# A change to a kernel

A Trainium2 kernel in raw Bass. Each change is traced through the code before it is run; then its result is given, and at the end why.

## The inputs

From the reference program:

~~~python
kernel_name = 'mk_perceiver_d1_seqx_r4_7ed362'
~~~

The reference program's inputs, by name, type and shape:

~~~text
x: float32 [1, 256, 512]
ctx_2048: float32 [1, 4096, 512]
mask_BxSx4224_bf0: bool [1, 256, 1056]
L0_xattn_wq: float32 [512, 512]
L0_xattn_wk: float32 [512, 512]
L0_xattn_wv: float32 [512, 512]
L0_xattn_wo: float32 [512, 512]
L0_attn_Wqa: float32 [512, 192]
L0_attn_g_qa: float32 [192]
L0_attn_Wqb: float32 [192, 3072]
L0_attn_Wkva: float32 [512, 192]
L0_attn_g_kva: float32 [128]
L0_attn_Wkvb: float32 [128, 4096]
L0_attn_Wo: float32 [2048, 512]
L0_ffn_router_w: float32 [512, 32]
L0_ffn_router_bias: float32 [32]
L0_ffn_w_gate: float32 [32, 512, 256]
L0_ffn_w_up: float32 [32, 512, 256]
L0_ffn_w_down: float32 [32, 256, 512]
L0_ffn_sw_gate: float32 [512, 512]
L0_ffn_sw_up: float32 [512, 512]
L0_ffn_sw_down: float32 [512, 512]
~~~

## The kernel

This version passes the check below. Parts that the changes do not touch are left out, as marked.

~~~python
from contextlib import ExitStack
import numpy as np
import concourse.bass as bass
from concourse import mybir
F32 = mybir.dt.float32
F32R = mybir.dt.float32r
ALU = mybir.AluOpType
ACT = mybir.ActivationFunctionType
AX = mybir.AxisListType.X
P = 128
T = 256
D = 512
NC = D // P
CTX = 4096
NG = CTX // 512
KEYS = CTX + T
HEADS, NOPE, ROPE, VDIM = 16, 128, 64, 128
Q_RANK, KV_RANK = 192, 128
QB = Q_RANK - P
PAIRS = HEADS // 2
E, GROUPS, TOP_GROUPS, TOP, I = 32, 8, 4, 8, 256
PER = E // GROUPS
SHARED = 2
NE = E + SHARED
ROUTED_SCALE = 2.5
LN_EPS, RMS_EPS = 1e-5, 1e-6
XSCALE = 1.0 / float(np.sqrt(D))
MSCALE = float(NOPE + ROPE) ** -0.5
MASKED = -1e30
TAKEN = -3e38
T_WQ, T_WK, T_CT, T_WV, T_CN, T_WO, T_QKV, T_M = 0, 1, 2, 10, 11, 19, 20, 21
T_E = T_M + PAIRS
OFF = (0, 1280, 2304)
SLOT = 3072
X_SIZES = (1024, 1024)
Q_SIZES = (768, 768)
M_SIZES = (896, 1024)
# ... lines 38 to 52 stand in the diff
V_H = V_LN3 + 4
class Tile:
    def __init__(self, j, s):
        self.slot = s % 2
        self.loaded = (j + (s // 2 + 1)) * 16
        self.number = j * 2 + s
    def split(self, k):
        return self.number + 1 if k < 2 else self.number + (1 - T_E)
    def free(self, k):
        return self.number - 1 if k < 2 else self.number + (-1 - T_E)
def perceiver_layer(nc, x, small, wq, wk, wv, wo, ctx_t, ctx_n, w_qkv, w_rope, w_mla, w_exp, out):
    with ExitStack() as ctx:
        def sb(name, shape, dt=F32):
            return ctx.enter_context(nc.sbuf_tensor(name, shape, dt))
        def sem(name):
            return ctx.enter_context(nc.semaphore(name))
        bank = [ctx.enter_context(nc.psum_tensor(f"bank{b}", [P, 512], F32)) for b in range(8)]
        raw = sb("raw", [P, 2, SLOT])
        w_hi = sb("w_hi", [P, 2, SLOT], F32R)
        w_lo = sb("w_lo", [P, 2, SLOT], F32R)
        smalls = sb("smalls", [P, C_END])
        first_rows = sb("first_rows", [P, 2 * (D + P)])
        res = first_rows[:, :].rearrange("p (h n) -> p h n", h=2)[:, :, 0:D]
# ... lines 76 to 104 stand in the diff
        def op(at, *shape):
            v = operands[:, at:at + int(np.prod(shape))]
            names = "abc"[:len(shape)]
            if len(shape) == 1:
                return v
# ... lines 110 to 118 stand in the diff
        kvc_hi, kvc_lo = ckr_hi[:, 0, :], ckr_lo[:, 0, :]
        kr_hi, kr_lo = ckr_hi[:, 1, :], ckr_lo[:, 1, :]
        mqk_hi, mqk_lo = op(4608, 2, 2, T), op(5632, 2, 2, T)
        mq_hi, mq_lo = mqk_hi[:, :, 0, :], mqk_lo[:, :, 0, :]
        mk_hi, mk_lo = mqk_hi[:, :, 1, :], mqk_lo[:, :, 1, :]
        mv_hi, mv_lo = op(7168, 2, 2, T), op(8192, 2, 2, T)
        mpt_hi, mpt_lo = op(9216, 2, 512), op(10240, 2, 512)
# ... lines 126 to 132 stand in the diff
        qkv_row = row(2176, 768).rearrange("p (h n) -> p h n", h=2)
        qc_row = row(640, 512).rearrange("p (h n) -> p h n", h=2)
        kvc_row = row(1408, 256).rearrange("p (h n) -> p h n", h=2)
# ... lines 136 to 158 left out
        used = [sem(f"used{k}") for k in range(3)]
        bank_full = [sem(f"bank_full{b}") for b in range(8)]
        ev_hi = sem("ev_hi")
        ev_lo = sem("ev_lo")
# ... lines 163 to 166 left out
        power_set = sem("power_set")
        var_ready = sem("var_ready")
        rstd_ready = sem("rstd_ready")
# ... lines 170 to 178 stand in the diff
        last_rope = sem("last_rope")
        rows_ready = sem("rows_ready")
        m_bias_ready = sem("m_bias_ready")
# ... lines 182 to 200 left out
        def split_hi(act, t, k, sizes, first=False):
            act.wait_ge((loaded_b if k else loaded_a)[t.slot], t.loaded)
            if not first:
                act.wait_ge(used[k], t.free(k))
            at, n = OFF[k], sizes[k]
            act.copy(w_hi[:, t.slot, at:at + n], raw[:, t.slot, at:at + n]).then_inc(hi_split[k], 1)
        def split_lo(eng, t, k, sizes):
            eng.wait_ge(hi_split[k], t.split(k))
            at, n = OFF[k], sizes[k]
            eng.tensor_tensor(w_lo[:, t.slot, at:at + n], raw[:, t.slot, at:at + n],
                              w_hi[:, t.slot, at:at + n].bitcast(F32), ALU.subtract) \
               .then_inc(lo_split[k], 1)
# ... lines 213 to 226 left out
        def out_hi(act, b, full, hi, n, rows=slice(0, P), at=0, scale=1.0):
            act.wait_ge(bank_full[b], full)
            act.activation(hi, bank[b][rows, at:at + n], ACT.Copy, scale=scale).then_inc(ev_hi, 1)
        def out_lo(dve, b, number, hi, lo, n, rows=slice(0, P), at=0):
            dve.wait_ge(ev_hi, number)
            dve.tensor_tensor(lo, bank[b][rows, at:at + n], hi.bitcast(F32), ALU.subtract) \
               .then_inc(ev_lo, 1)
        def flat(v):
            return v.rearrange("p a b -> p (a b)")
        def half(h):
            return slice(h * P, h * P + P)
        def chunks(v, b, h, rows, at, n):
            return v[rows, at:at + n, half(h)], bank[b][rows, 0:n * P].rearrange("p (c n) -> p c n", c=n)
        def half_hi(act, b, full, hi, h, n, rows=slice(0, P), at=0):
# ... lines 241 to 243 left out
        def half_lo(dve, b, number, hi, lo, h, n, rows=slice(0, P), at=0):
# ... lines 245 to 248 left out
        def tokens_hi(act, b, full, hi, h):
            for k in range(2):
                half_hi(act, b + k, full, hi, h, 2, at=2 * k)
        def tokens_lo(dve, b, number, hi, lo, h):
            for k in range(2):
                half_lo(dve, b + k, number + k, hi, lo, h, 2, at=2 * k)
# ... lines 255 to 266 left out
        def rope_keys(eng, h):
# ... lines 268 to 276 left out
            both = [P, 2, ROPE]
            eng.tensor_tensor(kr_row[:, h, :].rearrange("p (d n) -> p d n", d=2),
                              kr_cos[h].unsqueeze(1).broadcast_to(both), kr_sin[h].unsqueeze(1).broadcast_to(both),
                              ALU.add).then_inc(kr_done, 1)
        block = ctx.enter_context(nc.Block())
        @block.sync
        def _(sp):
            def load(t, src, sizes, first=False):
                for part, k, at, n in ((loaded_a, 0, 0, sizes[0]), (loaded_b, 1, sizes[0], sum(sizes[1:]))):
                    if not first:
                        sp.wait_ge(lo_split[k], t.free(k))
                    sp.dma_start(raw[:, t.slot, OFF[k]:OFF[k] + n], src[:, at:at + n]).then_inc(part[t.slot], 16)
# ... lines 289 to 296 left out
            sp.dma_start(rope_raw, w_rope[:, :, :]).then_inc(rope_w_loaded, 16)
# ... lines 298 to 314 left out
            for k, (h, at, n) in enumerate(((0, 0, 512), (1, 0, 256), (1, 256, 256))):
                sp.wait_ge(res_done, 4 + 2 * NE - 1 + k)
                sp.dma_start(out[:, h, at:at + n], res[:, h, at:at + n]).then_inc(stored, 16)
            sp.wait_ge(stored, 48)
        @block.tensor
        def _(pe):
            def product(o, a, b, start, stop, told=None):
                ins = pe.matmul(o, a[0], b[0], start=start, stop=False)
                if told is not None:
# ... lines 324 to 331 stand in the diff
                pe.wait_ge(lo_split[k], t.split(k))
            def wcols(t, at, n, rows=P):
                return w_hi[0:rows, t.slot, at:at + n], w_lo[0:rows, t.slot, at:at + n]
            def x_chunk(t, c, at=0, n=512):
                return wcols(t, OFF[c // 2] + (c % 2) * 512 + at, n)
            def transpose_half(src, h, b, ready_sem, count, told=None):
                pe.wait_ge(ready_sem, count)
                for c in range(NC):
                    ins = pe.transpose(bank[b + c // 2][:, (c % 2) * P:(c % 2) * P + P],
                                       src[:, h, c * P:c * P + P], ident)
                    if told is not None and c == 0:
                        ins.then_inc(told, 1)
                    if c % 2:
                        ins.then_inc(bank_full[b + c // 2], 1)
            def project_t(t, first_bank, told=None, split=None):
                for m in range(NC):
                    b = first_bank + m // 2
                    for c in range(NC):
                        if m == 0 and c % 2 == 0:
                            ready(t, c // 2)
                            if split is not None:
                                pe.wait_ge(ev_lo, split + c // 2)
                        ins = product(bank[b][:, (m % 2) * T:(m % 2) * T + T], x_chunk(t, c, m * P, P),
                                      (xt_hi[:, c, :], xt_lo[:, c, :]), c == 0, c == NC - 1,
                                      told if m == c == 0 else None)
                        if m == NC - 1 and c == 1:
# ... lines 358 to 379 stand in the diff
            def project_q():
                for c in range(NC):
                    if c % 2:
                        ready(Tile(0, T_WQ), c // 2)
                    else:
                        pe.wait_ge(wq_lo_split, c // 2 + 1)
                        pe.wait_ge(ev_lo, V_LN1 + 2 + c // 2)
                    for m in range(NC):
# ... lines 388 to 390 left out
                        if c == 1 and m == NC - 1:
                            ins.then_inc(used[0], 1)
# ... lines 393 to 400 left out
            for h in range(2):
                transpose_half(xn, h, 4 * h, xn_ready, h + 1)
                for _ in range(2 + 2 * h):
                    zeros(7, True)
            project_q()
            project_t(Tile(0, T_WK), 4, told=used[1])
# ... lines 407 to 423 stand in the diff
            score_group(0, 1)
# ... lines 425 to 482 stand in the diff
                pe.wait_ge(qc_ready, 2 * (h + 1))
                for c in range(2):
                    ins = pe.transpose(bank[4 + 3 * h][:, c * P:c * P + P], qc_row[:, h, c * P:c * P + P], ident)
                ins.then_inc(bank_full[4 + 3 * h], 1)
            def transpose_kv(h):
                pe.wait_ge(rows_ready, h + 1)
                pe.transpose(bank[5 + h][:, 0:P], kvc_row[:, h, :], ident)
                ins = pe.transpose(bank[5 + h][:, P:2 * P], kr_row[:, h, :], ident)
                ins.then_inc(bank_full[5 + h], 1)
            def qkv_half(h, midway):
                t = Tile(0, T_QKV)
                for c in range(NC):
                    if c % 2 == 0:
                        pe.wait_ge(ev_lo, V_LN2 + 2 * h + c // 2)
# ... lines 497 to 500 left out
                    if h == 1 and c == 1:
                        ins.then_inc(used[0], 1)
# ... lines 503 to 521 left out
            pe.wait_ge(ev_lo, V_C)
# ... lines 523 to 526 left out
            pe.wait_ge(ev_lo, V_C + 1)
# ... lines 528 to 547 left out
            def rope_scores(told=None):
                for h, at, n in ((1, 0, T), (0, T, P)):
                    for a, b in ((qr_hi, kr_hi), (qr_hi, kr_lo), (qr_lo, kr_hi)):
                        for hd in range(2):
                            rows = slice(hd * ROPE, hd * ROPE + ROPE)
                            ins = pe.matmul(bank[2 + hd][:, at:at + n], a[rows, h, :], b[rows, 0:n],
                                            start=h == 1 and a is qr_hi and b is kr_hi, stop=False,
                                            skip_group_check=True)
# ... lines 556 to 590 left out
            def pair_step(j, s, first_out=False):
# ... lines 592 to 613 left out
                normed, rope = j * 8 + 4 * s, j * 2 + (s + 2)
# ... lines 615 to 649 left out
            last = Tile(0, T_M + PAIRS - 1)
            ring = (PAIRS - 1) % 2
            def score_last():
# ... lines 653 to 661 left out
                for d in range(2):
                    for a, b in ((qr_hi, kr_hi), (qr_hi, kr_lo), (qr_lo, kr_hi)):
                        for hd in range(2):
                            h = hd ^ d
                            rows = slice(hd * ROPE, hd * ROPE + ROPE)
# ... lines 667 to 799 left out
            def down_last():
                s = NE - 1
                t = Tile(0, T_E + s)
                pe.wait_ge(ev_lo, V_H + s)
                ready(t, 1)
                for h, b, at, n in ((0, 6, 0, 512), (1, 7, 0, 256), (1, 0, 256, 256)):
                    if b > 5:
                        pe.wait_ge(res_done, 2 * s + h + 1)
# ... lines 808 to 814 left out
        def _(act):
# ... lines 816 to 827 left out
            for b in range(2):
                out_hi(act, 4 + b, F45["k"], flat(k_hi[:, 2 * b:2 * b + 2, :]), 512)
            act.wait_ge(small_loaded, 16)
            act.copy(flat(rw_hi[:, :, :]), smalls[:, C_RW:C_RW + NC * E]).then_inc(consts_rounded, 1)
            act.wait_ge(rope_w_loaded, 16)
            for c in (slice(0, 2), slice(2, 4)):
                act.copy(rope_w[:, 0, c, :], rope_raw[:, c, :]).then_inc(rope_w_hi, 1)
            with act.Fori(0, NG // 2) as j:
# ... lines 836 to 880 stand in the diff
            tokens_hi(act, 4, F45["ln2"], xt_hi, 1)
            def compressed_q_hi(h):
                half_hi(act, 4 + 3 * h, (F67 if h else F45)["c"], qc_hi, h, 2)
            def compressed_kv_hi(h):
                half_hi(act, 5 + h, (F67 if h else F45)["c"], ckr_hi, h, 2)
            def rope_rows(h, g):
                b = h if g else 2 + h
                act.wait_ge(bank_full[b], (F01 if g else F23)["rope"])
                act.copy(q_raw[:, h, g * 512:g * 512 + 512], bank[b][:, :]).then_inc(q_raw_ready, 1)
# ... lines 890 to 902 left out
            def head_exps(j, s, hd):
                for i, (h, at, n) in enumerate(((1, 0, T), (0, T, P))):
# ... lines 905 to 907 left out
                    act.activation(p, p, ACT.Exp, bias=m_bias[:, k:k + 1], scale=-1.0,
                                   accum_out=m_sum[:, k:k + 1]).then_inc(m_exp, 1)
# ... lines 910 to 924 left out
            act.activation(qr_hi, bank[5][:, 0:T].rearrange("p (h n) -> p h n", h=2), ACT.Copy).then_inc(ev_hi, 1)
# ... lines 926 to 944 left out
            def last_exp(h, hd):
# ... lines 946 to 949 left out
                act.activation(p, p, ACT.Exp, bias=m_bias[:, k:k + 1], scale=-1.0,
                               accum_out=m_sum[:, k:k + 1]).then_inc(m_exp, 1)
# ... lines 952 to 1004 left out
        def _(dve):
            step = [0]
            def then(ins):
                step[0] += 1
                ins.then_inc(vec, 1)
                dve.wait_ge(vec, step[0])
# ... lines 1011 to 1017 left out
            def normalize(h, roots):
                dve.wait_ge(rstd_ready, roots)
                dve.tensor_scalar(xn[:, h, :], res[:, h, :], mean_var[:, h, 0:1], rstd[:, h:h + 1],
                                  ALU.subtract, ALU.mult).then_inc(xn_ready, 1)
            def add_to_residual(b, full, h, number):
                dve.wait_ge(bank_full[b + h], full)
                dve.tensor_tensor(res[:, h, :], bank[b + h][:, :], res[:, h, :], ALU.add) \
                   .then_inc(res_done, 1)
                dve.wait_ge(res_done, number)
# ... lines 1027 to 1043 left out
            for k in range(2):
                split_lo(dve, Tile(0, T_CT), k, X_SIZES)
            split_pair_lo(V_K, 4, k_hi, k_lo)
            dve.wait_ge(consts_rounded, 1)
            dve.tensor_tensor(flat(rw_lo[:, :, :]), smalls[:, C_RW:C_RW + NC * E],
                              flat(rw_hi[:, :, :]).bitcast(F32), ALU.subtract).then_inc(rw_split, 1)
            for k, c in enumerate((slice(0, 2), slice(2, 4))):
# ... lines 1051 to 1097 stand in the diff
                dve.tensor_scalar(xn[:, h, :], res[:, h, :], mean_var[:, h, 0:1], None, ALU.subtract) \
                   .then_inc(xn_ready, 1)
                dve.tensor_scalar(var_eps[:, h:h + 1], mean_var[:, h, 1:2], LN_EPS, None, ALU.add) \
                   .then_inc(var_ready, 1)
            def gained_q(h):
                dve.wait_ge(bank_full[2 + h], F23["qkv"])
                both = [P, 2, QB]
                dve.tensor_tensor(qc_row[:, h, 0:P], bank[2 + h][:, 0:P], smalls[:, C_GQ:C_GQ + P],
                                  ALU.mult).then_inc(qc_ready, 1)
                dve.tensor_tensor(qc_row[:, h, P:2 * P].rearrange("p (d n) -> p d n", d=2),
                                  bank[2 + h][:, P:Q_RANK].unsqueeze(1).broadcast_to(both),
                                  smalls[:, C_GQ + P:C_GQ + Q_RANK].unsqueeze(1).broadcast_to(both),
                                  ALU.mult).then_inc(qc_ready, 1)
# ... lines 1111 to 1122 left out
            def kv_rows(h):
                dve.wait_ge(rstd_ready, 5 + h)
                dve.wait_ge(kr_done, h + 1)
                dve.scalar_tensor_tensor(out=kvc_row[:, h, :], in0=qkv_row[:, h, Q_RANK:Q_RANK + KV_RANK],
                                         scalar=rstd[:, 3 + 2 * h:4 + 2 * h], in1=smalls[:, C_GKV:C_GKV + KV_RANK],
                                         op0=ALU.mult, op1=ALU.mult).then_inc(rows_ready, 1)
            def query_scales():
                roots = rstd[:, 2:6].rearrange("p (h k) -> p h k", k=2)[:, :, 0]
                then(dve.tensor_tensor(q_root[:, :], roots, rstd[:, 0:2], ALU.mult))
                dve.tensor_scalar(q_neg[:, :], q_root[:, :], -MSCALE, None, ALU.mult).then_inc(q_scale_ready, 1)
                dve.wait_ge(q_scale_ready, 1)
            def compressed_q_lo(h):
# ... lines 1135 to 1149 stand in the diff
            gained_q(0)
            scaled_rows(0)
            mean_square(0, 0)
# ... lines 1153 to 1170 left out
            def head_bias(j, s, hd):
                dve.wait_ge(bank_full[2 + hd], j * 4 + (F23["scores"] + 2 * s))
                for h, at, n in ((1, 0, T), (0, T, P)):
                    masked_scores(2 + hd, at, n, pair_probs[:, hd, at:at + n], h, 2 * hd + h)
            def head_normalize(j, s, hd):
                dve.wait_ge(m_exp, j * 8 + (4 * s + 2 * hd + 2))
                k = slice(2 * hd, 2 * hd + 2)
                dve.reciprocal(m_inv[:, k], m_sum[:, k]).then_inc(m_inv_ready, 1)
                dve.wait_ge(m_inv_ready, j * 4 + (2 * s + hd + 1))
                for h, at, n in ((1, 0, T), (0, T, P)):
                    v = pair_probs[:, hd, at:at + n]
                    dve.tensor_scalar(v, v, m_inv[:, 2 * hd + h:2 * hd + h + 1], None, ALU.mult).then_inc(m_norm, 1)
# ... lines 1183 to 1367 left out
            def last_add():
                s = NE - 1
                for h, b, full, at, n in ((0, 6, F6["moe"] + s // 2, 0, 512), (1, 7, F7["moe"] + s // 2, 0, 256),
                                          (1, 0, F01["moe"] + NE // 2, 256, 256)):
                    dve.wait_ge(bank_full[b], full)
                    dve.wait_ge(res_done, 3 + 2 * s + h)
                    dve.scalar_tensor_tensor(out=res[:, h, at:at + n], in0=bank[b][:, 0:n], scalar=weights[:, h, s:s + 1],
                                             in1=res[:, h, at:at + n], op0=ALU.mult, op1=ALU.add).then_inc(res_done, 1)
# ... lines 1376 to 1393 left out
        def _(pool):
            def root(n, at, cols):
                pool.wait_ge(var_ready, n)
                pool.tensor_tensor(rstd[:, at:at + cols], var_eps[:, at:at + cols], power[:, at:at + cols],
                                   ALU.pow).then_inc(rstd_ready, 1)
            pool.memset(zero_r.bitcast(F32)[:, :], 0.0).then_inc(zeroed, 1)
            pool.memset(power[:, :], -0.5).then_inc(power_set, 1)
# ... lines 1401 to 1406 stand in the diff
                root(3 + h, h, 1)
            pool.wait_ge(lo_split[1], Tile(0, T_QKV).split(1))
            split_lo(pool, Tile(0, T_M), 1, M_SIZES)
# ... lines 1410 to 1412 left out
            for pair in range(1, PAIRS):
# ... lines 1414 to 1417 left out
                else:
                    pool.wait_ge(bank_full[3], F23["pt"] + 2 * (pair - 2))
# ... lines 1420 to 1422 left out
def _rope_tables():
    half = np.arange(0, ROPE, 2, dtype=np.float32) / np.float32(ROPE)
# ... lines 1425 to 1431 left out
def kernel(**inputs):
# ... lines 1433 to 1435 left out
    rows = np.zeros((P, 2, D + P), np.float32)
# ... lines 1437 to 1441 left out
    for at, table in ((C_COS, cos), (C_SIN, sin)):
# ... lines 1443 to 1470 left out
        return np.stack(np.split(w, 2, axis=axis))
# ... lines 1472 to 1490 left out
~~~

## The check

Each version is built for the chip and then run in the instruction-level simulator with its race detector on. The run must end, and the outputs must be finite and agree with the reference within bounds. A version can fail by a data race, a semaphore race, a deadlock, NaN or inf, wrong values, a read of memory that it has not written, or a refusal by the build. The simulator fills memory that was never written with NaN and refuses most reads of bytes that still belong to an earlier tile.

## Change 1, to the kernel above

~~~diff
--- before.py
+++ after.py
@@ -38,15 +38,17 @@
 E_SIZES = (1280, 1024, 768)
 C_MASK, C_COS, C_SIN, C_RW, C_BIAS, C_GQ, C_GKV, C_TIE = 0, 256, 512, 768, 896, 960, 1152, 1280
 C_END = C_TIE + 2 * GROUPS * GROUPS
-F01 = dict(ln1=1, s_even=2, s_new=6, pt_even=7, ot=11, ln2=12, rope=13, y=14, ln3=15, h_t=16, moe=16)
-F23 = dict(q=1, s_odd=2, pt_new=6, pt_odd=7, ot=11, qkv=12, rope=13, scores=14, pt=15, ln3=30, moe=30)
+F01 = dict(ln1=1, s_even=2, ln2=8, rope=9, y=10, ln3=11, h_t=12, moe=12)
+F0 = dict(s_new=6, sums=7)
+F1 = dict(tops=6, top_all=7)
+F23 = dict(q=1, s_odd=2, o=6, qkv=7, rope=8, scores=9, pt=10, ln3=25, moe=25)
 F45 = dict(ln1=1, k=2, v=3, wo=4, ln2=5, c=6)
 F4 = dict(qk=7, o_last=15, rows=16, moe=17)
 F5 = dict(rope_t=7, o=8, o_last=15, rows=16, moe=17)
-F67 = dict(pv=1, c=2, rows=11)
+F67 = dict(o=1, c=2, rows=11)
 F6 = dict(v=3, router=12, moe=13)
 F7 = dict(qk=3, score=12, moe=13)
-V_LN1, V_Q, V_K, V_V, V_PT, V_OT, V_LN2, V_C, V_M0 = 1, 5, 7, 9, 11, 29, 33, 37, 41
+V_LN1, V_Q, V_K, V_P0, V_V, V_PN, V_P1, V_OT, V_LN2, V_C, V_M0 = 1, 5, 7, 9, 12, 14, 15, 22, 26, 30, 34
 V_MLA = V_M0 + 4
 PER_PAIR = 6
 V_LN3 = V_MLA + (PAIRS - 1) * PER_PAIR + 4
@@ -76,29 +78,25 @@
         ident = first_rows[:, D:D + P]
         zero_r = sb("zero_r", [P, P], F32R)
         xn = sb("xn", [P, 2, D])
+        var_eps = sb("var_eps", [P, 6])
+        power = sb("power", [P, 6])
+        rstd = sb("rstd", [P, 6])
+        top_row = sb("top_row", [P, 2])
+        row_sum = sb("row_sum", [P, 2])
+        weights = sb("weights", [P, 2, NE])
         xt_hi = sb("xt_hi", [P, NC, T], F32R)
         xt_lo = sb("xt_lo", [P, NC, T], F32R)
-        probs = sb("probs", [P, 2, 2, 512])
-        o_row = sb("o_row", [P, 2, D])
+        rope_raw = sb("rope_raw", [P, 4, 512])[:, :, :]
+        tops = sb("tops", [P, 4, T])
         rw_hi = sb("rw_hi", [P, NC, E], F32R)
         rw_lo = sb("rw_lo", [P, NC, E], F32R)
         stat = sb("stat", [P, 2, 6])
         mean_var = sb("mean_var", [P, 2, 2])
-        var_eps = sb("var_eps", [P, 6])
-        power = sb("power", [P, 6])
-        rstd = sb("rstd", [P, 6])
-        row_max = sb("row_max", [P, 2, NG + 1])
-        neg_max = sb("neg_max", [P, 2])
-        exp_bias = sb("exp_bias", [P, 2])
-        sums = sb("sums", [P, 2, NG + 1])
-        row_sum = sb("row_sum", [P, 2])
         row_inv = sb("row_inv", [P, 2])
         m_bias = sb("m_bias", [P, 4])
         m_sum = sb("m_sum", [P, 4])
         m_inv = sb("m_inv", [P, 4])
-        weights = sb("weights", [P, 2, NE])
         rope_w = sb("rope_w", [P, 2, 4, 512], F32R)
-        rope_raw = probs[:, :, :, :].rearrange("p a b n -> p (a b) n")
         q_neg = sb("q_neg", [P, 2])
         q_root = sb("q_root", [P, 2])
         operands = sb("operands", [P, 11776], F32R)
@@ -110,9 +108,10 @@
             return v.rearrange(f"p ({' '.join(names)}) -> p {' '.join(names)}",
                                **dict(zip(names[1:], shape[1:])))
         q_hi, q_lo = op(0, NC, T), op(1024, NC, T)
-        k_hi, k_lo = op(2048, NC, T), op(3072, NC, T)
-        v_hi, v_lo = op(4096, 2, D), op(5120, 2, D)
-        pt_hi, pt_lo = op(6144, 2, 2, 512), op(8192, 2, 2, 512)
+        k_hi, k_lo = op(2064, NC, T), op(3088, NC, T)
+        v_hi, v_lo = op(4112, 2, D), op(5136, 2, D)
+        pt_hi, pt_lo = op(6272, 2, 4, T), op(8320, 2, 4, T)
+        new_pt_hi, new_pt_lo = op(10368, 2, T), op(10880, 2, T)
         ot_hi, ot_lo = op(0, NC, T), op(1024, NC, T)
         qc_hi, qc_lo = op(2048, 2, T), op(2560, 2, T)
         ckr_hi, ckr_lo = op(3072, 2, T), op(3840, 2, T)
@@ -126,7 +125,13 @@
         qr_hi, qr_lo = mpt_hi[:, :, 384:512], mpt_lo[:, :, 384:512]
         mo_hi, mo_lo = op(6656, 2, T), op(11264, 2, T)
         h_hi, h_lo = op(0, 2, 512), op(1024, 2, 512)
-        scores = sb("scores", [P, 2, KEYS])
+        score_rows = sb("score_rows", [P, 2 * KEYS])
+        scores = score_rows[:, :].rearrange("p (h n) -> p h n", h=2)
+        def by_keys(at, n):
+            return score_rows[:, at:at + n * T].rearrange("p (k t) -> p k t", t=T)
+        new_keys = by_keys(CTX * 2, 2)
+        top_pair, top, top_all = tops[:, 0:2, :], tops[:, 2, :], tops[:, 3, :]
+        total_parts = xn[:, :, :].rearrange("p h (k t) -> p (h k) t", t=T)
         def row(at, n):
             return scores[:, 0, at:at + n]
         squares = row(1664, 320), row(2944, 320)
@@ -170,9 +175,14 @@
         xn_ready = sem("xn_ready")
         s_copied = sem("s_copied")
         s_max = sem("s_max")
-        bias_ready = sem("bias_ready")
+        top_ready = sem("top_ready")
+        top_row_ready = sem("top_row_ready")
+        top_shared = sem("top_shared")
+        lowered = sem("lowered")
+        lowered_late = sem("lowered_late")
         p_ready = sem("p_ready")
-        o_ready = sem("o_ready")
+        summed = sem("summed")
+        totals = sem("totals")
         res_done = sem("res_done")
         kr_part = sem("kr_part")
         kr_done = sem("kr_done")
@@ -324,8 +334,10 @@
                     ins.then_inc(told, 1)
                 pe.matmul(o, a[0], b[1], start=False, stop=False)
                 return pe.matmul(o, a[1], b[0], start=False, stop=stop)
-            def added(o, a, b, start, stop):
-                pe.matmul(o, a[0], b[0], start=start, stop=False, skip_group_check=True)
+            def added(o, a, b, start, stop, told=None):
+                ins = pe.matmul(o, a[0], b[0], start=start, stop=False, skip_group_check=True)
+                if told is not None:
+                    ins.then_inc(told, 1)
                 pe.matmul(o, a[0], b[1], start=False, stop=False, skip_group_check=True)
                 return pe.matmul(o, a[1], b[0], start=False, stop=stop, skip_group_check=True)
             def ready(t, k):
@@ -358,22 +370,6 @@
                             ins.then_inc(used[0], 1)
                     if m % 2:
                         ins.then_inc(bank_full[b], 1)
-            def project_rows(t, a_hi, a_lo, first_bank, width=512, told=None, split=None, midway=(None, None)):
-                for h in range(2):
-                    for c in range(NC):
-                        if split is not None and c % 2 == 0:
-                            pe.wait_ge(ev_lo, split + 2 * h + c // 2)
-                        if h == 0 and c % 2 == 0:
-                            ready(t, c // 2)
-                        w = wcols(t, OFF[c // 2] + (c % 2) * width, width)
-                        ins = product(bank[first_bank + h][:, 0:width],
-                                      (a_hi[:, c, half(h)], a_lo[:, c, half(h)]), w, c == 0, c == NC - 1,
-                                      told if h == c == 0 else None)
-                        if h == 1 and c == 1:
-                            ins.then_inc(used[0], 1)
-                        if c == 1 and midway[h] is not None:
-                            midway[h]()
-                    ins.then_inc(bank_full[first_bank + h], 1)
             def zeros(b, stop):
                 pe.matmul(bank[b][:, :].rearrange("p (a b) -> p a b", a=4), zero_r[:, :],
                           zero_r[:, :].unsqueeze(1).broadcast_to([P, 4, P]), start=True, stop=stop)
@@ -407,17 +403,18 @@
             pe.wait_ge(ev_lo, V_Q + 1)
             def score_group(j, s):
                 t = Tile(j, T_CT + s)
-                for h in range(2):
-                    b = 2 * (s % 2) + h
+                for pair in range(2):
+                    b = 2 * (s % 2) + pair
                     if not isinstance(j, int):
-                        pe.wait_ge(s_copied, j * 4 + (2 * s + h - 3))
+                        pe.wait_ge(s_copied, j * 4 + (2 * s + pair - 3))
                     for c in range(NC):
-                        if h == 0 and c % 2 == 0:
+                        if pair == 0 and c % 2 == 0:
                             ready(t, c // 2)
-                        ins = product(bank[b][:, :], (q_hi[:, c, half(h)], q_lo[:, c, half(h)]),
-                                      x_chunk(t, c), c == 0, c == NC - 1,
-                                      used[1] if h == c == 0 else None)
-                        if h == 1 and c == 1:
+                        for k in range(2):
+                            ins = added(bank[b][:, k * T:k * T + T], x_chunk(t, c, (2 * pair + k) * P, P),
+                                        (q_hi[:, c, :], q_lo[:, c, :]), c == k == 0, c == NC - 1,
+                                        used[1] if pair == c == k == 0 else None)
+                        if pair == 1 and c == 1:
                             ins.then_inc(used[0], 1)
                     ins.then_inc(bank_full[b], 1)
             score_group(0, 0)
@@ -425,58 +422,114 @@
             with pe.Fori(1, NG // 2) as j:
                 score_group(j, 0)
                 score_group(j, 1)
-            for h in range(2):
-                pe.wait_ge(s_copied, 2 * (NG - 2) + h + 1)
-                for c in range(NC):
-                    ins = product(bank[h][:, 0:T], (q_hi[:, c, half(h)], q_lo[:, c, half(h)]),
-                                  (k_hi[:, c, :], k_lo[:, c, :]), c == 0, c == NC - 1,
-                                  used[1] if h == c == 0 else None)
-                ins.then_inc(bank_full[h], 1)
-            project_rows(Tile(0, T_WV), xt_hi, xt_lo, 4)
-            def transpose_probs(ring, exps, blocks=4, told=None):
+            pe.wait_ge(s_copied, 2 * (NG - 2) + 1)
+            for c in range(NC):
+                for k in range(2):
+                    ins = added(bank[0][:, k * T:k * T + T], (k_hi[:, c, half(k)], k_lo[:, c, half(k)]),
+                                (q_hi[:, c, :], q_lo[:, c, :]), c == k == 0, c == NC - 1,
+                                used[1] if c == k == 0 else None)
+            ins.then_inc(bank_full[0], 1)
+            def transpose_tops():
+                pe.wait_ge(top_ready, 1)
                 for h in range(2):
-                    pe.wait_ge(p_ready, exps + (h + 1))
-                    for k in range(blocks):
-                        ins = pe.transpose(bank[2 * ring + h][:, k * P:k * P + P],
-                                           probs[:, ring, h, k * P:k * P + P], ident)
-                        if told is not None and h == k == 0:
-                            ins.then_inc(told, 1)
-                    ins.then_inc(bank_full[2 * ring + h], 1)
-            def times_values(ring, t, number, last=False, midway=None):
+                    ins = pe.transpose(bank[1][:, half(h)], top[:, half(h)], ident)
+                ins.then_inc(bank_full[1], 1)
+            def share_tops():
+                pe.wait_ge(top_row_ready, 1)
                 for h in range(2):
-                    pe.wait_ge(ev_lo, number + h)
+                    ins = pe.transpose(bank[1][:, T + h * P:T + h * P + P],
+                                       top_row[:, h:h + 1].broadcast_to([P, P]), ident)
+                ins.then_inc(bank_full[1], 1)
+            def project_values():
+                t = Tile(0, T_WV)
+                for h in range(2):
+                    for c in range(NC):
+                        if h == 0 and c % 2 == 0:
+                            ready(t, c // 2)
+                        ins = product(bank[4 + h][:, :], (xt_hi[:, c, half(h)], xt_lo[:, c, half(h)]),
+                                      x_chunk(t, c), c == 0, c == NC - 1)
+                        if h == 1 and c == 1:
+                            ins.then_inc(used[0], 1)
+                        if h == 0 and c == 1:
+                            transpose_tops()
+                    ins.then_inc(bank_full[4 + h], 1)
+                    if h == 0:
+                        share_tops()
+            project_values()
+            out_banks = 6, 7, 2, 3
+            def context_chunk(t, k, m):
+                return x_chunk(t, k, m * P, P)
+            def times_first():
+                t = Tile(0, T_CN)
+                for k in range(4):
+                    pe.wait_ge(ev_lo, V_P0 + min(k, 2))
+                    if k % 2 == 0:
+                        ready(t, k // 2)
+                    for m in range(NC):
+                        ins = product(bank[out_banks[m]][:, 0:T], context_chunk(t, k, m),
+                                      (pt_hi[:, 0, k, :], pt_lo[:, 0, k, :]), k == 0, False,
+                                      used[1] if k == m == 0 else None)
+                    if k == 1:
+                        ins.then_inc(used[0], 1)
+                ins.then_inc(used[1], 1)
+            def times_new():
+                pe.wait_ge(ev_lo, V_PN)
+                for k in range(2):
+                    for m in range(NC):
+                        product(bank[out_banks[m]][:, 0:T], (v_hi[:, k, m * P:m * P + P], v_lo[:, k, m * P:m * P + P]),
+                                (new_pt_hi[:, k, :], new_pt_lo[:, k, :]), False, False)
+            def times_context(j, s):
+                t = Tile(j, T_CN + s)
+                pe.wait_ge(ev_lo, j * 2 + (V_P1 + s - 1))
+                for k in range(4):
+                    if k % 2 == 0:
+                        ready(t, k // 2)
+                    for m in range(NC):
+                        ins = product(bank[out_banks[m]][:, 0:T], context_chunk(t, k, m),
+                                      (pt_hi[:, s % 2, k, :], pt_lo[:, s % 2, k, :]), False, False)
+                    if k == 1:
+                        ins.then_inc(used[0], 1)
+                ins.then_inc(used[1], 1)
+            def transpose_totals():
+                pe.wait_ge(totals, 2)
+                for h in range(2):
+                    ins = pe.transpose(bank[0][:, half(h)], total_parts[:, 0, half(h)], ident)
+                ins.then_inc(bank_full[0], 1)
+            def times_last():
+                s = NG - 1
+                t = Tile(0, T_CN + s)
+                pe.wait_ge(ev_lo, V_P1 + s - 1)
+                for m in range(NC):
+                    if m == NC - 1:
+                        transpose_totals()
                     for k in range(4):
-                        if h == 0 and k % 2 == 0:
+                        if m == 0 and k % 2 == 0:
                             ready(t, k // 2)
-                        ins = product(bank[6 + h][:, :], (pt_hi[:, ring, h, k * P:k * P + P],
-                                                          pt_lo[:, ring, h, k * P:k * P + P]),
-                                      x_chunk(t, k), False, last and k == 3)
-                        if h == 1 and k == 1:
+                        ins = product(bank[out_banks[m]][:, 0:T], context_chunk(t, k, m),
+                                      (pt_hi[:, s % 2, k, :], pt_lo[:, s % 2, k, :]), False, k == 3)
+                        if m == NC - 1 and k == 1:
                             ins.then_inc(used[0], 1)
-                            if midway is not None:
-                                midway()
-                    if last:
-                        ins.then_inc(bank_full[6 + h], 1)
-                if not last:
-                    ins.then_inc(used[1], 1)
-            transpose_probs(1, 0, blocks=2, told=used[1])
-            transpose_probs(0, 2)
-            for h in range(2):
-                pe.wait_ge(ev_lo, V_PT + h)
-                for k in range(2):
-                    product(bank[6 + h][:, :], (pt_hi[:, 1, h, k * P:k * P + P], pt_lo[:, 1, h, k * P:k * P + P]),
-                            (v_hi[:, k, :], v_lo[:, k, :]), k == 0, False)
+                    ins.then_inc(bank_full[out_banks[m]], 1)
+            times_first()
+            times_new()
             with pe.Fori(0, NG // 2 - 1) as j:
-                transpose_probs(1, j * 4 + 4)
-                times_values(0, Tile(j, T_CN), j * 4 + (V_PT + 2))
-                transpose_probs(0, j * 4 + 6)
-                times_values(1, Tile(j, T_CN + 1), j * 4 + (V_PT + 4))
-            transpose_probs(1, 2 * NG)
-            times_values(0, Tile(0, T_CN + 6), V_PT + 14)
-            times_values(1, Tile(0, T_CN + 7), V_PT + 16, last=True,
-                         midway=lambda: transpose_half(o_row, 0, 0, o_ready, 1))
-            project_rows(Tile(0, T_WO), ot_hi, ot_lo, 4, told=used[1], split=V_OT,
-                         midway=(lambda: transpose_half(o_row, 1, 2, o_ready, 2), None))
+                times_context(j, 1)
+                times_context(j, 2)
+            times_last()
+            def project_out():
+                t = Tile(0, T_WO)
+                for h in range(2):
+                    for c in range(NC):
+                        if h == 0:
+                            pe.wait_ge(ev_lo, V_OT + c)
+                            if c % 2 == 0:
+                                ready(t, c // 2)
+                        ins = product(bank[4 + h][:, :], (ot_hi[:, c, half(h)], ot_lo[:, c, half(h)]),
+                                      x_chunk(t, c), c == 0, c == NC - 1, used[1] if h == c == 0 else None)
+                        if h == 1 and c == 1:
+                            ins.then_inc(used[0], 1)
+                    ins.then_inc(bank_full[4 + h], 1)
+            project_out()
             def rest(k):
                 return slice(k * QB, k * QB + QB)
             def transpose_q(h):
@@ -836,45 +889,52 @@
                 for s in range(2):
                     for k in range(2):
                         split_hi(act, Tile(j, T_CT + s + 1), k, X_SIZES)
-                    for h in range(2):
-                        b = 2 * s + h
+                    for pair in range(2):
+                        b = 2 * s + pair
                         act.wait_ge(bank_full[b], j + (F01["s_even"] if s == 0 else F23["s_odd"]))
-                        act.copy(scores[:, h, bass.ds(j * 1024 + s * 512, 512)], bank[b][:, :]) \
+                        act.copy(score_rows[:, bass.ds(j * 2048 + (s * 1024 + pair * 512), 512)], bank[b][:, :]) \
                            .then_inc(s_copied, 1)
-            for h in range(2):
-                act.wait_ge(bank_full[h], F01["s_new"])
-                act.copy(scores[:, h, CTX:KEYS], bank[h][:, 0:T]).then_inc(s_copied, 1)
             for k in range(2):
                 split_hi(act, Tile(0, T_CN), k, X_SIZES)
-            def exps(ring, at, n, sum_at):
-                for h in range(2):
-                    act.activation(probs[:, ring, h, 0:n], scores[:, h, at], ACT.Exp, bias=exp_bias[:, h:h + 1],
-                                   scale=XSCALE, accum_out=sums[:, h, sum_at]).then_inc(p_ready, 1)
-            def probs_hi(ring, full, n=512):
-                for h in range(2):
-                    out_hi(act, 2 * ring + h, full, pt_hi[:, ring, h, 0:n], n)
-            act.wait_ge(bias_ready, 1)
-            exps(1, slice(CTX, KEYS), T, slice(NG, NG + 1))
-            exps(0, slice(0, 512), 512, slice(0, 1))
+            act.wait_ge(bank_full[0], F0["s_new"])
+            act.copy(flat(new_keys), bank[0][:, :]).then_inc(s_copied, 1)
+            def exps(v):
+                act.activation(v, v, ACT.Exp, scale=XSCALE).then_inc(p_ready, 1)
+            def probs_hi(ps, hi, v):
+                act.wait_ge(p_ready, ps)
+                act.activation(hi, v, ACT.Copy).then_inc(ev_hi, 1)
+            for i, (at, n) in enumerate(((0, 1), (1, 1), (2, 2))):
+                act.wait_ge(lowered, i + 1)
+                v = score_rows[:, at * T:(at + n) * T]
+                exps(v)
+                probs_hi(i + 1, flat(pt_hi[:, 0, at:at + n, :]), v)
+            act.copy(top_all, bank[1][:, T:2 * T]).then_inc(top_shared, 1)
             for b in range(2):
                 out_hi(act, 4 + b, F45["v"], v_hi[:, b, :], 512)
-            probs_hi(1, F23["pt_new"], T)
-            exps(1, slice(512, 1024), 512, slice(1, 2))
-            probs_hi(0, F01["pt_even"])
+            act.wait_ge(lowered, 4)
+            exps(flat(new_keys))
+            probs_hi(4, flat(new_pt_hi[:, :, :]), flat(new_keys))
+            split_hi(act, Tile(0, T_CN + 1), 0, X_SIZES)
+            act.wait_ge(lowered, 5)
+            exps(score_rows[:, 1024:2048])
+            probs_hi(5, flat(pt_hi[:, 1, :, :]), score_rows[:, 1024:2048])
+            split_hi(act, Tile(0, T_CN + 1), 1, X_SIZES)
             with act.Fori(0, NG // 2 - 1) as j:
-                for s in range(2):
-                    exps(s, bass.ds(j * 1024 + (s + 2) * 512, 512), 512, bass.ds(j * 2 + (s + 2), 1))
-                    probs_hi(1 - s, j + (F23["pt_odd"] if s == 0 else F01["pt_even"] + 1))
-                    for k in range(2):
-                        split_hi(act, Tile(j, T_CN + s + 1), k, X_SIZES)
-            probs_hi(1, F23["pt_odd"] + 3)
-            for s in (NG - 1, NG):
-                for k in range(2):
-                    split_hi(act, Tile(0, T_CN + s), k, X_SIZES)
-            tokens_hi(act, 0, F01["ot"], ot_hi, 0)
+                for s in (2, 3):
+                    t = Tile(j, T_CN + s)
+                    v = score_rows[:, bass.ds(j * 2048 + s * 1024, 1024)]
+                    act.wait_ge(lowered_late, j * 2 + (s - 1))
+                    exps(v)
+                    split_hi(act, t, 0, X_SIZES)
+                    act.wait_ge(used[1], t.free(1))
+                    probs_hi(j * 2 + (s + 4), flat(pt_hi[:, s % 2, :, :]), v)
+                    split_hi(act, t, 1, X_SIZES)
+            for k in range(2):
+                split_hi(act, Tile(0, T_WO), k, X_SIZES)
+            for c, (b, full) in enumerate(((6, F67["o"]), (7, F67["o"]), (2, F23["o"]), (3, F23["o"]))):
+                out_hi(act, b, full, ot_hi[:, c, :], T)
             for k in range(2):
                 split_hi(act, Tile(0, T_QKV), k, Q_SIZES)
-            tokens_hi(act, 2, F23["ot"], ot_hi, 1)
             split_hi(act, Tile(0, T_M), 0, M_SIZES)
             tokens_hi(act, 0, F01["ln2"], xt_hi, 0)
             split_hi(act, Tile(0, T_M), 1, M_SIZES)
@@ -1051,47 +1111,77 @@
                 dve.wait_ge(rope_w_hi, k + 1)
                 dve.tensor_tensor(rope_w[:, 1, c, :], rope_raw[:, c, :], rope_w[:, 0, c, :].bitcast(F32),
                                   ALU.subtract).then_inc(rope_w_lo, 1)
+            dve.memset(top_pair, TAKEN).then_inc(s_max, 1)
             with dve.Fori(0, NG // 2) as j:
                 for s in range(2):
                     for k in range(2):
                         split_lo(dve, Tile(j, T_CT + s + 1), k, X_SIZES)
-                    for h in range(2):
-                        dve.wait_ge(s_copied, j * 4 + (2 * s + h + 1))
-                        dve.tensor_reduce(row_max[:, h, bass.ds(j * 2 + s, 1)],
-                                          scores[:, h, bass.ds(j * 1024 + s * 512, 512)], AX, ALU.max) \
+                    for pair in range(2):
+                        n = 2 * s + pair + 1
+                        dve.wait_ge(s_copied, j * 4 + n)
+                        dve.wait_ge(s_max, j * 4 + n)
+                        dve.tensor_tensor(flat(top_pair), flat(top_pair),
+                                          score_rows[:, bass.ds(j * 2048 + (s * 1024 + pair * 512), 512)], ALU.max) \
                            .then_inc(s_max, 1)
-            for h in range(2):
-                dve.wait_ge(s_copied, 2 * NG + h + 1)
-                dve.tensor_reduce(row_max[:, h, NG:NG + 1], scores[:, h, CTX:KEYS], AX, ALU.max) \
-                   .then_inc(s_max, 1)
-            dve.wait_ge(s_max, 2 * NG + 2)
-            then(dve.tensor_reduce(neg_max[:, :], row_max[:, :, :], AX, ALU.max, negate=True))
-            dve.tensor_scalar(exp_bias[:, :], neg_max[:, :], XSCALE, None, ALU.mult).then_inc(bias_ready, 1)
             for k in range(2):
                 split_lo(dve, Tile(0, T_CN), k, X_SIZES)
+            dve.wait_ge(bank_full[0], F0["s_new"])
+            dve.wait_ge(s_max, 2 * NG + 1)
+            dve.tensor_tensor(flat(top_pair), flat(top_pair), bank[0][:, :], ALU.max).then_inc(s_max, 1)
+            dve.wait_ge(s_max, 2 * NG + 2)
+            dve.tensor_tensor(top, top_pair[:, 0, :], top_pair[:, 1, :], ALU.max).then_inc(top_ready, 1)
+            dve.wait_ge(bank_full[1], F1["tops"])
+            dve.tensor_reduce(top_row[:, :], bank[1][:, 0:T].rearrange("p (h k) -> p h k", h=2), AX, ALU.max) \
+               .then_inc(top_row_ready, 1)
+            def lower(v, n):
+                both = [P, n, T]
+                dve.tensor_tensor(v, v, bank[1][:, T:2 * T].unsqueeze(1).broadcast_to(both), ALU.subtract) \
+                   .then_inc(lowered, 1)
+            def probs_lo(number, hi, lo, v):
+                dve.wait_ge(ev_hi, number)
+                dve.tensor_tensor(lo, v, hi.bitcast(F32), ALU.subtract).then_inc(ev_lo, 1)
+            def first_lo(i, at, n):
+                probs_lo(V_P0 + i, pt_hi[:, 0, at:at + n, :], pt_lo[:, 0, at:at + n, :], by_keys(at * T, n))
+            dve.wait_ge(bank_full[1], F1["top_all"])
+            lower(by_keys(0, 1), 1)
+            lower(by_keys(T, 1), 1)
+            first_lo(0, 0, 1)
+            lower(by_keys(2 * T, 2), 2)
+            first_lo(1, 1, 1)
+            first_lo(2, 2, 2)
+            dve.wait_ge(s_copied, 2 * NG + 1)
+            lower(new_keys, 2)
+            lower(by_keys(1024, 4), 4)
             for b in range(2):
                 out_lo(dve, 4 + b, V_V + b, v_hi[:, b, :], v_lo[:, b, :], 512)
-            def probs_lo(ring, number, n=512):
-                for h in range(2):
-                    out_lo(dve, 2 * ring + h, number + h, pt_hi[:, ring, h, 0:n], pt_lo[:, ring, h, 0:n], n)
-            probs_lo(1, V_PT, T)
-            probs_lo(0, V_PT + 2)
+            probs_lo(V_PN, new_pt_hi[:, :, :], new_pt_lo[:, :, :], new_keys)
+            split_lo(dve, Tile(0, T_CN + 1), 0, X_SIZES)
+            probs_lo(V_P1, pt_hi[:, 1, :, :], pt_lo[:, 1, :, :], by_keys(1024, 4))
+            split_lo(dve, Tile(0, T_CN + 1), 1, X_SIZES)
             with dve.Fori(0, NG // 2 - 1) as j:
-                for s in range(2):
-                    probs_lo(1 - s, j * 4 + (V_PT + 4 + 2 * s))
-                    for k in range(2):
-                        split_lo(dve, Tile(j, T_CN + s + 1), k, X_SIZES)
-            probs_lo(1, V_PT + 16)
-            for s in (NG - 1, NG):
-                for k in range(2):
-                    split_lo(dve, Tile(0, T_CN + s), k, X_SIZES)
-            dve.wait_ge(p_ready, 2 * (NG + 1))
-            then(dve.tensor_reduce(row_sum[:, :], sums[:, :, :], AX, ALU.add))
-            then(dve.reciprocal(row_inv[:, :], row_sum[:, :]))
-            def normalize_output(h):
-                dve.wait_ge(bank_full[6 + h], F67["pv"])
-                dve.tensor_scalar(o_row[:, h, :], bank[6 + h][:, :], row_inv[:, h:h + 1], None, ALU.mult) \
-                   .then_inc(o_ready, 1)
+                for s in (2, 3):
+                    t = Tile(j, T_CN + s)
+                    split_lo(dve, t, 0, X_SIZES)
+                    probs_lo(j * 2 + (V_P1 + s - 1), flat(pt_hi[:, s % 2, :, :]), flat(pt_lo[:, s % 2, :, :]),
+                             score_rows[:, bass.ds(j * 2048 + s * 1024, 1024)])
+                    split_lo(dve, t, 1, X_SIZES)
+            for k in range(2):
+                split_lo(dve, Tile(0, T_WO), k, X_SIZES)
+            def total_rows():
+                dve.wait_ge(summed, NG)
+                dve.tensor_tensor(total_parts[:, 0:2, :], total_parts[:, 0:2, :], total_parts[:, 2:4, :], ALU.add) \
+                   .then_inc(totals, 1)
+                dve.wait_ge(totals, 1)
+                dve.tensor_tensor(total_parts[:, 0, :], total_parts[:, 0, :], total_parts[:, 1, :], ALU.add) \
+                   .then_inc(totals, 1)
+                dve.wait_ge(bank_full[0], F0["sums"])
+                then(dve.tensor_reduce(row_sum[:, :], bank[0][:, 0:T].rearrange("p (h k) -> p h k", h=2), AX, ALU.add))
+                then(dve.reciprocal(row_inv[:, :], row_sum[:, :]))
+            def add_attended(h):
+                dve.wait_ge(bank_full[4 + h], F45["wo"])
+                dve.scalar_tensor_tensor(out=res[:, h, :], in0=bank[4 + h][:, :], scalar=row_inv[:, h:h + 1],
+                                         in1=res[:, h, :], op0=ALU.mult, op1=ALU.add).then_inc(res_done, 1)
+                dve.wait_ge(res_done, h + 1)
             def center(h):
                 then(dve.bn_stats(stat[:, h, :], res[:, h, :]))
                 then(dve.bn_aggr(mean_var[:, h, :], stat[:, h, :]))
@@ -1135,15 +1225,14 @@
                 half_lo(dve, 4 + 3 * h, V_C + h, qc_hi, qc_lo, h, 2)
             def compressed_kv_lo(h):
                 half_lo(dve, 5 + h, V_C + 2 + h, ckr_hi, ckr_lo, h, 2)
-            normalize_output(0)
-            tokens_lo(dve, 0, V_OT, ot_hi, ot_lo, 0)
-            normalize_output(1)
-            split_lo(dve, Tile(0, T_QKV), 0, Q_SIZES)
-            tokens_lo(dve, 2, V_OT + 2, ot_hi, ot_lo, 1)
-            split_lo(dve, Tile(0, T_QKV), 1, Q_SIZES)
-            add_to_residual(4, F45["wo"], 0, 1)
+            total_rows()
+            for c, b in enumerate((6, 7, 2, 3)):
+                out_lo(dve, b, V_OT + c, ot_hi[:, c, :], ot_lo[:, c, :], T)
+            for k in range(2):
+                split_lo(dve, Tile(0, T_QKV), k, Q_SIZES)
+            add_attended(0)
             center(0)
-            add_to_residual(4, F45["wo"], 1, 2)
+            add_attended(1)
             tokens_lo(dve, 0, V_LN2, xt_hi, xt_lo, 0)
             center(1)
             tokens_lo(dve, 4, V_LN2 + 2, xt_hi, xt_lo, 1)
@@ -1401,6 +1490,28 @@
             pool.wait_ge(power_set, 1)
             for h in range(2):
                 root(h + 1, h, 1)
+            def lower(g):
+                v = by_keys(g * 1024, 4)
+                pool.tensor_tensor(v, v, top_all.unsqueeze(1).broadcast_to([P, 4, T]), ALU.subtract) \
+                    .then_inc(lowered_late, 1)
+            def add_up(g):
+                pool.wait_ge(p_ready, g + 4)
+                pool.wait_ge(summed, g)
+                pool.tensor_tensor(total_parts, total_parts, by_keys(g * 1024, 4), ALU.add).then_inc(summed, 1)
+            pool.wait_ge(top_shared, 1)
+            pool.wait_ge(s_copied, 2 * NG)
+            lower(2)
+            lower(3)
+            pool.wait_ge(p_ready, 5)
+            pool.tensor_tensor(total_parts, by_keys(0, 4), by_keys(1024, 4), ALU.add).then_inc(summed, 1)
+            lower(4)
+            pool.wait_ge(summed, 1)
+            pool.tensor_tensor(total_parts[:, 0:2, :], total_parts[:, 0:2, :], new_keys, ALU.add).then_inc(summed, 1)
+            for g in range(2, NG - 3):
+                lower(g + 3)
+                add_up(g)
+            for g in range(NG - 3, NG):
+                add_up(g)
             pool.wait_ge(lo_split[0], Tile(0, T_QKV).split(0))
             split_lo(pool, Tile(0, T_M), 0, M_SIZES)
             for h in range(2):
~~~

### Trace

1. Hunks in order.
 - Constants: new F01/F0/F1/F23/F67 counts and V_* numbers.
 - Buffers: `probs`, `o_row`, `row_max`, `sums` go. `tops`, `top_row` and a separate `rope_raw` arrive.
 - Operand offsets for k, v, pt move, and new_pt arrives. `score_rows` arrives with key-major views of it, and `total_parts` lies over `xn`.
 - Semaphores `top_ready`, `top_row_ready`, `top_shared`, `lowered`, `lowered_late`, `summed`, `totals` are added.
 - PE: `added` takes `told`. `project_rows` goes. Scores are transposed on banks 0-3, tops and shared tops go to bank 1, outputs to banks 6, 7, 2, 3, totals to bank 0, and `project_out` writes banks 4 and 5.
 - ACT: flat score copies, in-place exps, hi parts, the `top_all` copy, four output chunks.
 - DVE: running max, `lower`, lo parts, `total_rows`, `add_attended`.
 - Pool: `lower(2..7)` and running sums.

2. Space and overlap. `probs` (8192 B) plus `o_row` (4096 B) equals `rope_raw` plus `tops` (8192 + 4096 B), and `scores` keeps 2*KEYS floats. Small buffers mostly shrink, so there is no growth. Operands: q 0-2048, k 2064-4112, v 4112-6160, pt 6272-10368, new_pt 10368-11392, inside 11776 and disjoint. `ot` lies over q, which is dead by then.

3. Bank counts.
 - Bank 0: ln1 1, even groups 2-5, new 6, sums 7, ln2 8.
 - Bank 1: 1, 2-5, tops 6, top_all 7, ln2 8.
 - Banks 2 and 3: q 1, 2-5, o 6, qkv 7.
 - Banks 6 and 7: o 1, c 2.
 - Banks 4 and 5: v 3, wo 4.
 All match. Later entries drop by 4 in F01 and 5 in F23, as they should.

4. ev_hi/ev_lo numbers. ACT order is probs 9, 10, 11, v 12-13, new 14, group 1 15, loop 16-21, outputs 22-25. DVE order is the same. In the loop `j*2 + (V_P1 + s - 1)` gives 16 at j=0, s=2 and 21 at j=2, s=3. V_LN2=26, V_C=30, V_M0=34 follow.

5. Score groups. `start` is `c == k == 0`, then k=1 writes the other half of the bank with start false. Does it add stale data? The Trainium skill's PSUM page says the first matmul clears the bits of the whole 2 KiB bank, so k=1 at c=0 overwrites. Later c accumulate both halves. The wait `j*4 + (2*s+pair-3)` at j=1, s=0, pair=0 is 1, the earlier bank 0 copy; at j=3, s=1, pair=1 it is 12, the earlier bank 3 copy. New scores wait for 13, which is the last bank 0 copy.

6. Layout. Stationary [d, 128 keys] against q [d, tokens] yields [keys, tokens]. Group g fills `score_rows` from g*1024, pair then k giving key chunks 0-3; the new keys sit at 8192-8704. Context rows [keys, d] times pt give [d, tokens], just what `ot_hi[:, c, :]` wants. Normalisation moves past the linear WO product to `add_attended`, per-token on partitions.

7. Maximum chain. The memset makes s_max 1; loop waits are 1 to 16, then 17 for the new keys and 18 before `top`. Transposing `top` puts tokens on partitions, the reduce gives `top_row` [P, 2], and transposing its broadcast gives each partition every token's maximum. `share_tops` waits for `top_row_ready`, so PE writes bank 1 after DVE's read. Subtracting a true maximum keeps Exp arguments at or below zero.

8. `lowered`: DVE posts 1, 2, 3, then 4 (new) and 5 (group 1); ACT waits 1, 2, 3, 4, 5. `lowered_late`: `lower(2)` posts 1 and ACT waits `j*2 + (s-1)` = 1, last 6 = `lower(7)`. Does Pool overwrite scores DVE still reads? `top_shared` follows `lowered` 3, after all max operations completed, and `s_copied` 16 covers the copies.

9. p_ready: first three exps 1-3, new 4, group 1 5, group 2 6, group 7 11. `add_up(g)` waits g+4. `summed` goes 1, 2, then 3-8; the wait g is 2 at g=2 and 7 at g=7, so the read-modify-write chain is ordered even across Pool cores. DVE waits for 8. Every sum keeps all chunks: 0+2, 1+3, then 0+1, then the transpose and reduce over partitions.

10. `xn` reuse. Old readers, the ln1 transposes, precede the scores. `center` rewrites `xn` only after DVE waits `bank_full[0]` 7, after the totals transposes.

11. used[1]. WQ 1, WK through CT6 2-9, CT7 at the new scores 10, WV at the first context product 11, CN0 12, CN1-CN6 13-18, CN7 19 in `project_out`. ACT's group 2 waits `t.free(1)` = 12 before rewriting pt ring 0; group 3 waits 13 for ring 1. DVE's lo write follows ev_hi and inherits this. used[0] has one increment per tile, each on the last reader of that half: `pair == c == 1` after k=1, `m == NC-1` and k=1 in `times_last`.

12. Deadlock? ACT's split of tile 12 half 0 needs WV used; PE there needs `top_ready` and `top_row_ready`, for which DVE needs from ACT only copies and splits that ACT makes before that split. Tile 12 half 1 needs used[1] 11, after ev_lo 9, available. WO tile 19 needs 18, posted by `times_context(2, 2)`. QKV half 1 needs 19, posted after ev_lo 22, which needs ACT's first output and the totals; ACT has already done both. No cycle shows.

13. Reuse of output banks. Banks 2 and 3 restart after ev_lo 9, after all copies (through the max chain). Bank 0 for totals follows DVE's `s_copied` 17. Banks 4 and 5 for WO follow ev_lo 12 and 13. QKV into 2 and 3 follows ev_lo 24 and 25. Different banks' groups interleave, one `start` each at k=0, so accumulation holds.

14. Do two engines ever read one bank unordered? Yes. On `bank_full[0]` 6, ACT copies bank 0 and DVE takes its maximum. After ev_hi 11, ACT's `top_all` copy reads bank 1 while DVE may reach `lower(new_keys, 2)`. The skill's PSUM page says reads against reads collide on the chip. Both are reads, so no data is unordered; whether the check flags them does not show in the printed lines.

15. Legality. Each DVE operation has one PSUM input, Pool touches only SBUF, and PSUM writes come from PE. The step-0 transpose operand and zero-bias Exp look ordinary. Hidden lines defining `pair_probs` are not shown.

16. Weighing. Counts, rings, layouts and reuse close. The riskiest new access is the double read of banks 0 and 1; as memory accesses, no write is unordered, and later writers are held by `s_copied` 17 and the ev_lo chain. The forecast is a pass, with a bank conflict report as the main alternative.

Verdict before the run: it passes the check (chance of passing: 75 in 100).

### Result

The version failed with a data race.

~~~text
PsumBankConflict: PSUM bank conflict (core 0): DVE READ(bank0) and the earlier Activation READ(bank0) both use PSUM bank 0, partitions 0-31, and nothing orders them: the earlier instruction is Activation instruction #54 and engine DVE is only synchronized with Activation instructions through #53.
Prior Instruction I-2217 : ACT TensorCopy wait:S[bank_full0]>=6 out=[dt.float32@score_rows_set+8192:[[8704, 128], [1, 512]]] in=[dt.float32@bank0_set:[[512, 128], [1, 512]]]  update:S[s_copied]++1
Current Instruction I-2834 : DVE TensorTensor wait:S[s_max]>=17 out=[dt.float32@tops_set:[[1024, 128], [1, 512]]] in=[dt.float32@tops_set:[[1024, 128], [1, 512]], dt.float32@bank0_set:[[512, 128], [1, 512]]] op=AluOpType.max  update:S[s_max]++1
~~~

## Trying a fix

Step 14 names this read pair: ACT #54 copies bank0 and posts `s_copied` 17; DVE, holding only `s_max` 17 and synchronized through #53, reads it too. The maximum needs that `s_copied` wait, and `lower(new_keys, 2)` needs `top_shared` 1 against step 14's bank 1 pair.

~~~diff
--- before.py
+++ after.py
@@ -1127,4 +1127,5 @@
                 split_lo(dve, Tile(0, T_CN), k, X_SIZES)
             dve.wait_ge(bank_full[0], F0["s_new"])
+            dve.wait_ge(s_copied, 2 * NG + 1)
             dve.wait_ge(s_max, 2 * NG + 1)
             dve.tensor_tensor(flat(top_pair), flat(top_pair), bank[0][:, :], ALU.max).then_inc(s_max, 1)
@@ -1150,5 +1151,5 @@
             first_lo(1, 1, 1)
             first_lo(2, 2, 2)
-            dve.wait_ge(s_copied, 2 * NG + 1)
+            dve.wait_ge(top_shared, 1)
             lower(new_keys, 2)
             lower(by_keys(1024, 4), 4)
~~~

The moved wait orders ACT's bank 0 copy before DVE's maximum and still covers `new_keys`. The new wait orders the `top_all` copy before DVE's later bank 1 reads; `lowered` 3 already orders the first three reads before it. Neither copy waits for anything DVE posts after its new wait, so no cycle arises, and no count changes. The remaining risk is a later fault that the first hid, likely in left-out lines. Chance of passing: 84 in 100.

The patched version passed the check.

The run confirms that the race is gone; the patched version was not run on a chip. The patch cures both read pairs and gives up their overlap. No run tested the `top_shared` hunk alone, so its need is not proven by one. The try's "holding only `s_max` 17" is false: DVE also waits by `dve.wait_ge(bank_full[0], F0["s_new"])`. The maximum could instead read `new_keys` from SBUF, after the same `s_copied` 17 wait (not run).

## Why change 1 failed

Two engines may not touch one PSUM bank in the same quadrant of 32 partitions unordered, even when both only read; the Trainium skill's PSUM page states it. Before the change DVE reduced `scores[:, h, CTX:KEYS]` in SBUF after `s_copied`, so only ACT read the bank.

If the reads overlap on a chip, that page reports `PSUM_COLLISION` and mostly wrong data. The failing version was not run on a chip.

The trace in hindsight. Step 14 went wrong. It named the exact bank 0 pair and cited the page saying that "reads against reads collide on the chip", then set the matter aside: "Both are reads, so no data is unordered; whether the check flags them does not show". Step 16 then rested the forecast on no write being unordered and kept a bank conflict report only as the main alternative. The two waits on `F0["s_new"]`, with no wait by DVE on ACT's bank 0 copy before its maximum, settled it before the run. DVE's last ACT wait there is for the tile split just before that copy.

Step 14's second pair also had no order in the code: after `ev_hi` 11, the `top_all` copy and `lower(new_keys, 2)` both read bank 1. It was likely the next report (not run), and the patched version orders it.

Step 13 checked the banks only against later writers. Step 15 counted PSUM inputs per instruction, which says nothing about two engines at once. Step 12 says of ACT's first output and the totals that "ACT has already done both". That is false for the totals: Pool's `add_up` and DVE's `total_rows` form them. Its finding that no cycle shows is not affected. The counts in steps 7 and 8 hold.

To carry over. When a change lets a second engine read a PSUM bank in the same quadrant as the first, look for waits that place one reader after the other's completion, directly or through other engines. A shared wait on the producer's `bank_full` does not order the two readers.
